# Filler matmuls in the TensorE prologue of the attention phase: their target bank, their count and the wait in front of them

A Trainium2 kernel in raw Bass, reviewed for correctness before it was run.

## The reference

~~~python
import numpy as np
import jax
import jax.numpy as jnp
def _softmax(x, axis=-1):
    return jax.nn.softmax(x, axis=axis)
def _gelu(x):
    return jax.nn.gelu(x, approximate=True)
def _silu(x):
    return jax.nn.silu(x)
def _sigmoid(x):
    return jax.nn.sigmoid(x)
def _layernorm(x, axis=-1, eps=1e-05):
    m = jnp.mean(x, axis=axis, keepdims=True)
    v = jnp.var(x, axis=axis, keepdims=True)
    return (x - m) / jnp.sqrt(v + eps)
def _scatter_add(tgt, idx, src, axis=0):
    return tgt.at[idx].add(src)
def _segment_sum(src, seg, n):
    return jax.ops.segment_sum(src, seg, n)
kernel_name = 'mk_flamingo_gated_d1_seqx_r8_055a3b'
def setup_inputs(seed: int=0):
    np.random.seed(seed)
    _w = jnp.asarray
    def _rec_inputs():
        import jax
        import jax.numpy as jnp
        _rk = jax.random.key(seed)
        x = -4.161e-06 + 1 * jax.random.normal(jax.random.fold_in(_rk, 1), (4, 256, 256), jnp.float32)
        _lenS = 256 - jax.random.randint(jax.random.fold_in(_rk, 7), (4,), 0, max(1, 256 // 4) + 1, jnp.int32)
        _lenS2 = 256 - jax.random.randint(jax.random.fold_in(_rk, 8), (4,), 0, max(1, 256 // 4) + 1, jnp.int32)
        _ctx_2048P = jax.random.normal(jax.random.fold_in(_rk, 11), (4, 16, 256), jnp.float32)
        _ctx_2048c = jax.random.dirichlet(jax.random.fold_in(_rk, 511), 0.3 * jnp.ones((16,), jnp.float32), (4, 256))
        _ctx_2048t = jnp.einsum('bsk,bkd->bsd', _ctx_2048c, _ctx_2048P)
        _ctx_2048t = _ctx_2048t * jax.lax.rsqrt(jnp.mean(jnp.square(_ctx_2048t)) + 1e-12) * 0.953939
        ctx_2048 = -0.000192764 + 0.999654 * (_ctx_2048t + 0.3 * jax.random.normal(jax.random.fold_in(_rk, 611), (4, 256, 256), jnp.float32))
        _g = jax.random.normal(jax.random.fold_in(_rk, 9001), (2, 1), jnp.float32)
        _g = jnp.sign(_g) * jnp.maximum(jnp.abs(_g), 1.0) + (_g == 0) * 1.0
        g_xattn = _g[0]
        g_ffn = _g[1]
        return (x, ctx_2048, g_xattn, g_ffn)
    x, ctx_2048, g_xattn, g_ffn = _rec_inputs()
    def _L0_xattn_setup():
        import jax, jax.numpy as jnp
        import numpy as np
        FP8_MAX = 448.0
        EPS = 1e-05
        def _fp8_roundtrip(x):
            return x.astype(jnp.float8_e4m3fn).astype(jnp.float32)
        def _div_clamp_fp8(x, scale):
            y = jnp.clip(x.astype(jnp.float32) / scale, -FP8_MAX, FP8_MAX)
            y = y.astype(jnp.bfloat16).astype(jnp.float32)
            return _fp8_roundtrip(y)
        def _ln(x, w, b):
            mu = jnp.mean(x, axis=-1, keepdims=True)
            var = jnp.mean(jnp.square(x - mu), axis=-1, keepdims=True)
            return (x - mu) * jax.lax.rsqrt(var + EPS) * w + b
        def _fp8_linear_pertensor(x, wq, w_scale, in_scale):
            xq = _div_clamp_fp8(x, in_scale)
            return jnp.einsum('bsi,oi->bso', xq * in_scale, wq) * w_scale
        def _gqa(q, k, v):
            scale = 1.0 / np.sqrt(q.shape[-1])
            scores = jnp.einsum('bsghd,btgd->bghst', q, k) * scale
            p = jax.nn.softmax(scores, axis=-1)
            return jnp.einsum('bghst,btgd->bsghd', p, v)
        key = jax.random.key(seed)
        ks = jax.random.split(key, 8)
        B, S, SC, H, NH, G, D = (2, 256, 64, 256, 16, 8, 128)
        def qw(k, out_f, in_f):
            w = jax.random.normal(k, (out_f, in_f), jnp.float32) * 0.02
            sc = jnp.max(jnp.abs(w)) / FP8_MAX
            return (_fp8_roundtrip(w / sc), sc.astype(jnp.float32))
        wq, wq_s = qw(ks[0], NH * D, H)
        wqx, wqx_s = qw(ks[1], NH * D, H)
        wk, wk_s = qw(ks[2], G * D, H)
        wv, wv_s = qw(ks[3], G * D, H)
        wproj, wp_s = qw(ks[4], H, 2 * NH * D)
        return {'hidden_states': jax.random.normal(ks[5], (B, S, H), jnp.float32), 'cond': jax.random.normal(ks[6], (B, SC, H), jnp.float32), 'ln_w': jnp.ones((H,), jnp.float32), 'ln_b': jnp.zeros((H,), jnp.float32), 'wq': wq, 'wq_scale': wq_s, 'q_in_scale': jnp.full((H,), 0.05, jnp.float32), 'wqx': wqx, 'wqx_scale': wqx_s, 'qx_in_scale': jnp.full((H,), 0.05, jnp.float32), 'wk': wk, 'wk_scale': wk_s, 'k_in_scale': jnp.full((H,), 0.05, jnp.float32), 'wv': wv, 'wv_scale': wv_s, 'v_in_scale': jnp.full((H,), 0.05, jnp.float32), 'w_kv_x': jax.random.normal(ks[7], (2 * G * D, H), jnp.float32) * 0.02, 'qln_w': jnp.ones((D,), jnp.float32), 'qln_b': jnp.zeros((D,), jnp.float32), 'kln_w': jnp.ones((D,), jnp.float32), 'kln_b': jnp.zeros((D,), jnp.float32), 'qxln_w': jnp.ones((D,), jnp.float32), 'qxln_b': jnp.zeros((D,), jnp.float32), 'kxln_w': jnp.ones((D,), jnp.float32), 'kxln_b': jnp.zeros((D,), jnp.float32), 'wproj': wproj, 'proj_w_scale': wp_s, 'proj_in_scale': jnp.asarray(0.05, jnp.float32), 'proj_smooth': jnp.full((2 * NH * D,), 0.05, jnp.float32)}
    _L0_xattn_all = _L0_xattn_setup()
    _L0_xattn_in = {k: v for k, v in _L0_xattn_all.items() if k in ('ln_w', 'ln_b', 'wq', 'wq_scale', 'q_in_scale', 'wqx', 'wqx_scale', 'qx_in_scale', 'wk', 'wk_scale', 'k_in_scale', 'wv', 'wv_scale', 'v_in_scale', 'w_kv_x', 'qln_w', 'qln_b', 'kln_w', 'kln_b', 'qxln_w', 'qxln_b', 'kxln_w', 'kxln_b', 'wproj', 'proj_w_scale', 'proj_in_scale', 'proj_smooth')}
    del _L0_xattn_all
    def _L0_ffn_setup():
        import jax, jax.numpy as jnp
        import numpy as np
        E, TOPK, H, I = (8, 2, 256, 512)
        SOFTCAP = 30.0
        key = jax.random.key(seed)
        ks = jax.random.split(key, 5)
        s = 1.0 / np.sqrt(H)
        si = 1.0 / np.sqrt(I)
        return {'hidden_states': jax.random.normal(ks[0], (4, 256, H), jnp.float32), 'w_gate': jax.random.normal(ks[1], (H, E), jnp.float32) * s, 'w1': jax.random.normal(ks[2], (E, H, I), jnp.float32) * s, 'w3': jax.random.normal(ks[3], (E, H, I), jnp.float32) * s, 'w2': jax.random.normal(ks[4], (E, I, H), jnp.float32) * si}
    _L0_ffn_all = _L0_ffn_setup()
    _L0_ffn_in = {k: v for k, v in _L0_ffn_all.items() if k in ('w_gate', 'w1', 'w3', 'w2')}
    del _L0_ffn_all
    return {'x': x, 'ctx_2048': ctx_2048, 'g_xattn': g_xattn, 'g_ffn': g_ffn, 'L0_xattn_ln_w': _L0_xattn_in['ln_w'], 'L0_xattn_ln_b': _L0_xattn_in['ln_b'], 'L0_xattn_wq': _L0_xattn_in['wq'], 'L0_xattn_wq_scale': _L0_xattn_in['wq_scale'], 'L0_xattn_q_in_scale': _L0_xattn_in['q_in_scale'], 'L0_xattn_wqx': _L0_xattn_in['wqx'], 'L0_xattn_wqx_scale': _L0_xattn_in['wqx_scale'], 'L0_xattn_qx_in_scale': _L0_xattn_in['qx_in_scale'], 'L0_xattn_wk': _L0_xattn_in['wk'], 'L0_xattn_wk_scale': _L0_xattn_in['wk_scale'], 'L0_xattn_k_in_scale': _L0_xattn_in['k_in_scale'], 'L0_xattn_wv': _L0_xattn_in['wv'], 'L0_xattn_wv_scale': _L0_xattn_in['wv_scale'], 'L0_xattn_v_in_scale': _L0_xattn_in['v_in_scale'], 'L0_xattn_w_kv_x': _L0_xattn_in['w_kv_x'], 'L0_xattn_qln_w': _L0_xattn_in['qln_w'], 'L0_xattn_qln_b': _L0_xattn_in['qln_b'], 'L0_xattn_kln_w': _L0_xattn_in['kln_w'], 'L0_xattn_kln_b': _L0_xattn_in['kln_b'], 'L0_xattn_qxln_w': _L0_xattn_in['qxln_w'], 'L0_xattn_qxln_b': _L0_xattn_in['qxln_b'], 'L0_xattn_kxln_w': _L0_xattn_in['kxln_w'], 'L0_xattn_kxln_b': _L0_xattn_in['kxln_b'], 'L0_xattn_wproj': _L0_xattn_in['wproj'], 'L0_xattn_proj_w_scale': _L0_xattn_in['proj_w_scale'], 'L0_xattn_proj_in_scale': _L0_xattn_in['proj_in_scale'], 'L0_xattn_proj_smooth': _L0_xattn_in['proj_smooth'], 'L0_ffn_w_gate': _L0_ffn_in['w_gate'], 'L0_ffn_w1': _L0_ffn_in['w1'], 'L0_ffn_w3': _L0_ffn_in['w3'], 'L0_ffn_w2': _L0_ffn_in['w2']}
def reference(x, ctx_2048, g_xattn, g_ffn, L0_xattn_ln_w, L0_xattn_ln_b, L0_xattn_wq, L0_xattn_wq_scale, L0_xattn_q_in_scale, L0_xattn_wqx, L0_xattn_wqx_scale, L0_xattn_qx_in_scale, L0_xattn_wk, L0_xattn_wk_scale, L0_xattn_k_in_scale, L0_xattn_wv, L0_xattn_wv_scale, L0_xattn_v_in_scale, L0_xattn_w_kv_x, L0_xattn_qln_w, L0_xattn_qln_b, L0_xattn_kln_w, L0_xattn_kln_b, L0_xattn_qxln_w, L0_xattn_qxln_b, L0_xattn_kxln_w, L0_xattn_kxln_b, L0_xattn_wproj, L0_xattn_proj_w_scale, L0_xattn_proj_in_scale, L0_xattn_proj_smooth, L0_ffn_w_gate, L0_ffn_w1, L0_ffn_w3, L0_ffn_w2):
    import jax
    import jax.numpy as jnp
    def _L0_xattn_ref(hidden_states, cond, ln_w, ln_b, wq, wq_scale, q_in_scale, wqx, wqx_scale, qx_in_scale, wk, wk_scale, k_in_scale, wv, wv_scale, v_in_scale, w_kv_x, qln_w, qln_b, kln_w, kln_b, qxln_w, qxln_b, kxln_w, kxln_b, wproj, proj_w_scale, proj_in_scale, proj_smooth):
        import jax, jax.numpy as jnp
        import numpy as np
        FP8_MAX = 448.0
        EPS = 1e-05
        def _fp8_roundtrip(x):
            return x.astype(jnp.float8_e4m3fn).astype(jnp.float32)
        def _div_clamp_fp8(x, scale):
            y = jnp.clip(x.astype(jnp.float32) / scale, -FP8_MAX, FP8_MAX)
            y = y.astype(jnp.bfloat16).astype(jnp.float32)
            return _fp8_roundtrip(y)
        def _ln(x, w, b):
            mu = jnp.mean(x, axis=-1, keepdims=True)
            var = jnp.mean(jnp.square(x - mu), axis=-1, keepdims=True)
            return (x - mu) * jax.lax.rsqrt(var + EPS) * w + b
        def _fp8_linear_pertensor(x, wq, w_scale, in_scale):
            xq = _div_clamp_fp8(x, in_scale)
            return jnp.einsum('bsi,oi->bso', xq * in_scale, wq) * w_scale
        def _gqa(q, k, v):
            scale = 1.0 / np.sqrt(q.shape[-1])
            scores = jnp.einsum('bsghd,btgd->bghst', q, k) * scale
            p = jax.nn.softmax(scores, axis=-1)
            return jnp.einsum('bghst,btgd->bsghd', p, v)
        b, s, _ = hidden_states.shape
        sc = cond.shape[1]
        d = qln_w.shape[0]
        nh = wq.shape[0] // d
        g = wk.shape[0] // d
        hpg = nh // g
        ln_out = _ln(hidden_states, ln_w, ln_b)
        q = _fp8_linear_pertensor(ln_out, wq, wq_scale, q_in_scale).reshape(b, s, g, hpg, d)
        q = _ln(q, qln_w, qln_b)
        k = _fp8_linear_pertensor(ln_out, wk, wk_scale, k_in_scale).reshape(b, s, g, d)
        k = _ln(k, kln_w, kln_b)
        v = _fp8_linear_pertensor(ln_out, wv, wv_scale, v_in_scale).reshape(b, s, g, d)
        core = _gqa(q, k, v).reshape(b, s, nh * d)
        qx = _fp8_linear_pertensor(ln_out, wqx, wqx_scale, qx_in_scale).reshape(b, s, g, hpg, d)
        qx = _ln(qx, qxln_w, qxln_b)
        kvx = jnp.einsum('bsi,oi->bso', cond, w_kv_x)
        kx, vx = jnp.split(kvx, 2, axis=-1)
        kx = _ln(kx.reshape(b, sc, g, d), kxln_w, kxln_b)
        vx = vx.reshape(b, sc, g, d)
        xout = _gqa(qx, kx, vx).reshape(b, s, nh * d)
        cat = jnp.concatenate([core, xout], axis=-1)
        catq = _div_clamp_fp8(cat, proj_smooth)
        return jnp.einsum('bsi,oi->bso', catq, wproj) * (proj_in_scale * proj_w_scale)
    def _L0_ffn_ref(hidden_states, w_gate, w1, w3, w2):
        import jax, jax.numpy as jnp
        import numpy as np
        E, TOPK, H, I = (8, 2, 256, 512)
        SOFTCAP = 30.0
        orig_shape = hidden_states.shape
        x = hidden_states.reshape(-1, H)
        logits = x @ w_gate
        logits = SOFTCAP * jnp.tanh(logits / SOFTCAP)
        probs = jax.nn.softmax(logits, axis=-1)
        _, idx = jax.lax.top_k(probs, TOPK)
        mask = jax.nn.one_hot(idx, E, dtype=probs.dtype).sum(-2)
        weights = probs * mask
        out = jnp.zeros_like(x)
        for e in range(E):
            h = jax.nn.silu(x @ w1[e]) * (x @ w3[e])
            out = out + h @ w2[e] * weights[:, e:e + 1]
        return out.reshape(orig_shape)
    x = x + jnp.tanh(g_xattn[0]) * _L0_xattn_ref(_layernorm(x, axis=-1), ctx_2048, L0_xattn_ln_w, L0_xattn_ln_b, L0_xattn_wq, L0_xattn_wq_scale, L0_xattn_q_in_scale, L0_xattn_wqx, L0_xattn_wqx_scale, L0_xattn_qx_in_scale, L0_xattn_wk, L0_xattn_wk_scale, L0_xattn_k_in_scale, L0_xattn_wv, L0_xattn_wv_scale, L0_xattn_v_in_scale, L0_xattn_w_kv_x, L0_xattn_qln_w, L0_xattn_qln_b, L0_xattn_kln_w, L0_xattn_kln_b, L0_xattn_qxln_w, L0_xattn_qxln_b, L0_xattn_kxln_w, L0_xattn_kxln_b, L0_xattn_wproj, L0_xattn_proj_w_scale, L0_xattn_proj_in_scale, L0_xattn_proj_smooth)
    x = x + jnp.tanh(g_ffn[0]) * _L0_ffn_ref(_layernorm(x, axis=-1), L0_ffn_w_gate, L0_ffn_w1, L0_ffn_w3, L0_ffn_w2)
    return x
_drawn_inputs = setup_inputs
def setup_inputs(seed=0):
    import zlib
    import numpy as np
    out = dict(_drawn_inputs(seed))
    spreads = {'L0_xattn_ln_w': (1.0, 0.6),
     'L0_xattn_ln_b': (0.0, 0.1),
     'L0_xattn_q_in_scale': (0.05000000074505806, 0.6),
     'L0_xattn_qx_in_scale': (0.05000000074505806, 0.6),
     'L0_xattn_k_in_scale': (0.05000000074505806, 0.6),
     'L0_xattn_v_in_scale': (0.05000000074505806, 0.6),
     'L0_xattn_qln_w': (1.0, 0.6),
     'L0_xattn_qln_b': (0.0, 0.8),
     'L0_xattn_kln_w': (1.0, 0.6),
     'L0_xattn_kln_b': (0.0, 0.8),
     'L0_xattn_qxln_w': (1.0, 0.6),
     'L0_xattn_qxln_b': (0.0, 0.773),
     'L0_xattn_kxln_w': (1.0, 0.6),
     'L0_xattn_kxln_b': (0.0, 0.8),
     'L0_xattn_proj_smooth': (0.05000000074505806, 0.2)}
    factors = {}
    for name, (base, spread) in spreads.items():
        noise = np.random.default_rng([zlib.crc32(name.encode()), seed]).standard_normal(out[name].shape)
        drawn = base * np.exp(spread * noise) if base else spread * noise
        out[name] = jnp.asarray(drawn.astype(out[name].dtype))
    for name, factor in factors.items():
        out[name] = (out[name] * factor).astype(out[name].dtype)
    return out
~~~

## The kernel before

This version passed the check below.

Parts that the change does not touch are left out, as marked.

~~~python
from collections import namedtuple
from contextlib import ExitStack
import concourse.bass as bass
from concourse import mybir
P = 128
F32, F32R = mybir.dt.float32, mybir.dt.float32r
BF16, F16, I16 = mybir.dt.bfloat16, mybir.dt.float16, mybir.dt.int16
ALU = mybir.AluOpType
ACT = mybir.ActivationFunctionType
AX = mybir.AxisListType.X
EPS = 1e-5
FP8_MAX = 448.0
GRID = 2.0 ** -8
CLIP = FP8_MAX * GRID
ROUND7 = 1.5 * 2.0 ** 23 * 2.0 ** 7
ROWS = 1.5 * 2.0 ** 23 * P
C_LNW, C_LNB, C_INS, C_HLN, C_SMOOTH, C_SCAL = 0, 2, 4, 12, 20, 52
N_COLS = 60
S_WQ, S_WQX, S_WK, S_WV, S_PROJ, S_PIN, S_GX, S_GF = range(8)
CAP = 30.0
TOP = 2
EARLY, EARLY_AT = 1184, 33416
Route = namedtuple("Route", "gate_w table ones before bias cap top top_i top_f pick chosen gap fgate bank "
                            "row_cleared e_loaded gw_loaded hat_stored sums_begun tables_cast f_gated gap_ready ranked places_set")
def attention(nc, x, ctxT, wT, wkvT, wpT, cols, eye, w_gate, tables, firsts, acc, attn_gate, ident, col, half, spare, row_norm,
              route, x_hat, out, expert_w, early, w1, w3, w2):
    B, S, H = x.shape
    T = B * S
    NT = T // P
    KT = H // P
    ST = S // P
    D = P
    G = 8
    BLK = 8 * D
    NC_C = 6
    HC = 2 * S
    es = ExitStack()
    with es:
        def sb(name, shape, dt=F32):
            return es.enter_context(nc.sbuf_tensor(name, shape, dt))
        def sem(name):
            return es.enter_context(nc.semaphore(name))
        def bank(name):
            return es.enter_context(nc.psum_tensor(name, [P, 512], F32))
# ... lines 45 to 59 left out
        QN = 2 * ST * NC_C * D
# ... lines 61 to 98 left out
        t_bank = [bank("t_0"), route.bank]
        o_bank, acc_bank = bank("o_bank"), bank("acc_bank")
        cols_loaded = sem("cols_loaded")
        x_loaded = [sem(f"x_loaded_{c}") for c in range(3)]
# ... lines 103 to 112 left out
        wp_hi_done, wp_ready = sem("wp_hi_done"), sem("wp_ready")
        pj_done, stats_ready, var_eps, rstd_ready, normq_done, normkv_done = (
            sem("pj_done"), sem("stats_ready"), sem("var_eps"), sem("rstd_ready"),
            sem("normq_done"), sem("normkv_done"))
        tq_done, aff_done, qhi_done, khi_done, ksplit_done, qsplit_done, xsplit_done = (
            sem("tq_done"), sem("aff_done"), sem("qhi_done"), sem("khi_done"), sem("ksplit_done"),
# ... lines 119 to 136 left out
        U = B * G
        CENTRED = (NC_C + 1, NC_C - 1)
        SCALES = ((0, 1, 2, 3, 4, 4, 5, None), (0, 1, 2, 3, 5, None, 7, 7))
        pt_bank, hd_bank = t_bank
        E = route.gate_w.shape[2]
        T_LANE, T_PLACE, T_BEFORE = firsts[0], firsts[4], firsts[-1]
        xnT = [start[:, b * KT * S:(b + 1) * KT * S].rearrange("p (k t) -> p k t", k=KT) for b in range(B)]
        HATS = [range(2 * b, 2 * b + 2) for b in range(B - 1)] + [range(NT - 2, NT - 1), range(NT - 1, NT)]
        RANKED = (range(0, NT - 2 * ST), range(NT - 2 * ST, NT - ST), range(NT - ST, NT))
        early_banks = ((pj_a, pj_b), s_bank, (o_bank, acc_bank), (pj_a, pj_b))
        chunks = ((0, 2), (2, 4), (4, 8))
        homes = (start[:, 0:4 * HC // 2], start[:, QN // 2:QN // 2 + 4 * HC // 2])
# ... lines 149 to 203 left out
                    sp.dma_start(w_raw[:, :, blk * D:(blk + n) * D], src[:, :, at:at + n * D]).then_inc(w_loaded, 16)
            def load_wp(g):
                for a in range(2):
                    sp.dma_start(wp_raw[:, 2 * a:2 * a + 2, :],
                                 wp_v[:, g * 2 + a * 2 * G:g * 2 + a * 2 * G + 2, :]).then_inc(wp_loaded, 16)
            def load_x(c):
                t = slice(*chunks[c])
                sp.dma_start(acc[:, t], x.rearrange("b (s p) h -> p (b s) h", p=P)[:, t]).then_inc(x_loaded[c], 16)
            def load_ctx(c):
                t = slice(chunks[c][0] * P, chunks[c][1] * P)
                sp.dma_start(ctx_raw[:, :, t], ctxT.rearrange("(k p) t -> p k t", p=P)[:, :, t]).then_inc(ctx_loaded[c], 16)
            load_x(0)
            sp.dma_start(col[:], cols).then_inc(cols_loaded, 16)
            sp.dma_start(ident[:], eye).then_inc(cols_loaded, 16)
            load_x(1)
            load_w(0)
            load_ctx(0)
            load_ctx(1)
            load_x(2)
            sp.dma_start(v0_raw, wq_v[:, :, 5 * G * D:5 * G * D + D]).then_inc(v0_loaded, 16)
            load_ctx(2)
            load_wp(0)
            for g in range(1, G):
                sp.wait_ge(w_ready, g)
                load_w(g)
                sp.wait_ge(wp_ready, g)
                load_wp(g)
            sp.dma_start(route.gate_w[:], w_gate.rearrange("(k p) e -> p k e", p=P)).then_inc(route.gw_loaded, 16)
            sp.dma_start(route.table[:], tables).then_inc(route.gw_loaded, 16)
            sp.wait_ge(w_ready, G)
            sp.dma_start(x1, x.rearrange("b (s p) h -> p (b s) h", p=P)).then_inc(x_reloaded, 16)
            def load_expert(e, some=(0, 1, 2)):
                n = KT * w1.shape[2]
                at = expert_w[:, 3 * e * n:3 * (e + 1) * n]
                for i in some:
                    w = (w1, w3, w2)[i]
                    rows = w.shape[1] // P
                    sp.dma_start(at[:, i * n:(i + 1) * n].rearrange("p (k c) -> p k c", k=rows),
                                 w[e].rearrange("(k p) c -> p k c", p=P)).then_inc(route.e_loaded, 16)
            sp.wait_ge(pj_done, 4 * U)
            for e in range(E - 1):
                load_expert(e)
            sp.wait_ge(acc_read, 4 * (G - 1))
            load_expert(E - 1, (0, 1))
            sp.wait_ge(tile_out, ST)
            load_expert(E - 1, (2,))
            sp.wait_ge(row_norm, NT)
            hat_rows = x_hat.rearrange("(t p) h -> p t h", p=P)
            sp.dma_start(hat_rows[:, 0:NT], acc[:]).then_inc(route.hat_stored, 16)
            sp.wait_ge(route.row_cleared, 1)
            sp.dma_start(hat_rows[:, NT, :], no_row).then_inc(route.hat_stored, 16)
            sp.dma_start(out.rearrange("b (s p) h -> p (b s) h", p=P), x1).then_inc(route.sums_begun, 16)
        @block.tensor
        def _(pe):
            def project_q(v, par, b, st, to=pj_a, free=None):
                n = 2 * v + st if free is None else free
                t0 = (b * ST + st) * P
                if above(n, 0):
                    pe.wait_ge(normq_done, n)
                for typ, c0 in ((0, 0), (1, 2 * D)):
                    for i, (k, part) in enumerate(((0, 0), (0, 1), (1, 0), (1, 1))):
                        m = pe.matmul(to[:, c0:c0 + 2 * D], xq[:, typ, k, t0:t0 + P],
                                      w_ring[:, par, part, k, c0:c0 + 2 * D], start=i == 0, stop=i == 3)
                m.then_inc(pj_done, 1)
            def project_kv(v, par, b, st, to=pj_b, free=None):
                n = 2 * v + st if free is None else free
                t0 = (b * ST + st) * P
                if above(n, 0):
                    pe.wait_ge(normkv_done, n)
                even, o0, o1, n = pair_of(v)
                for i, (k, part) in enumerate(((0, 0), (0, 1), (1, 0), (1, 1))):
                    pe.matmul(to[:, o0:o0 + n], xq[:, 2 if even else 3, k, t0:t0 + P],
                              w_ring[:, par, part, k, 4 * D + o0:4 * D + o0 + n], start=i == 0, stop=i == 3)
                trio = [(k, c, part) for k in range(KT) for c, part in ((ctx_hi, 0), (ctx_hi, 1), (ctx_lo, 0))]
                for i, (k, c, part) in enumerate(trio):
                    m = pe.matmul(to[:, o1:o1 + 2 * D], c[:, k, t0:t0 + P], w_ring[:, par, part, k, 4 * D + o1:6 * D + o1],
                                  start=i == 0, stop=i == len(trio) - 1)
                m.then_inc(pj_done, 1)
            def project_v0(to, half):
                for j in range(B):
                    t0 = (B * half + j) * P
                    for i, (k, part) in enumerate(((0, 0), (0, 1), (1, 0), (1, 1))):
                        m = pe.matmul(to[:, j * D:(j + 1) * D], xq[:, 3, k, t0:t0 + P], v0_w[:, part, k, :], start=i == 0, stop=i == 3)
                m.then_inc(v0_done, 1)
            def scores(u, b, a, st):
                f = 4 * u + 2 * a + st
                if st == 0 and a == 0:
                    pe.wait_ge(ksplit_done, u + 1)
                    pe.wait_ge(qsplit_done, u + 1)
                if st == 0 and a == 1:
                    pe.wait_ge(xsplit_done, u + 1)
                if above(f, 1):
                    pe.wait_ge(exp_done, f - 1)
                if f == B + 1:
                    pe.wait_ge(v0_split, 2)
                kc = home_of(b, 1) + a * S
                for h in range(2):
                    qc = home_of(b, 2 * a) + h * S + st * P
                    for i, (l, r) in enumerate(((qk_hi, qk_hi), (qk_hi, qk_lo), (qk_lo, qk_hi))):
                        m = pe.matmul(s_bank[st][:, h * S:(h + 1) * S], l[:, qc:qc + P], r[:, kc:kc + S], start=i == 0, stop=i == 2)
                m.then_inc(scores_done, 1)
            def turn_probs(u, a, st):
                f = 4 * u + 2 * a + st
                pe.wait_ge(probs_ready, f + 1)
                two = isinstance(u, int) and f > 4 * (U - 2)
                if above(f, 0):
                    pe.wait_ge(ptlo_done, f - 1 if two else f)
                if two and st == 1:
                    pe.wait_ge(normq_done, 2 * U)
                to = turned(u, a, st)
                for kt in range(ST):
                    for h in range(2):
                        c = (kt * 2 + h) * P
                        m = pe.transpose(to[:, c:c + P], probs[:, st, h * S + kt * P:h * S + (kt + 1) * P], ident[:])
                m.then_inc(pt_done, 1)
            def turn_heads(u, b, i, to=hd_bank):
                if i < 2:
                    pe.wait_ge((normq_done, normkv_done)[i], 2 * u + 2)
                if u > 0:
                    pe.wait_ge(aff_done, 3 * u + i)
                for j, blk in enumerate(((0, 1), (4, 5), (2, 3))[i]):
                    for st in range(ST):
                        c = (j * ST + st) * P
                        ahead = blk == 4 and u // B % 2 == 1
                        n = k_next[:, b, st, :] if ahead else qn[:, b % 2, st, blk * D:(blk + 1) * D]
                        m = pe.transpose(to[:, c:c + P], n, ident[:])
                m.then_inc(tq_done, 1)
            def values(u, b, a):
                pe.wait_ge(ptlo_done, 4 * u + 2 * a + 2)
                if above(2 * u + a, 0):
                    pe.wait_ge(o_read, 2 * u + a)
                vc = 0 if a else (2 if u // B % 2 == 0 else 1) * D
                trio = [(kt, l, r) for kt in range(ST) for l, r in ((v_hi, pt_hi), (v_lo, pt_hi), (v_hi, pt_lo))]
                for i, (kt, l, r) in enumerate(trio):
                    m = pe.matmul(o_bank[:], l[:, b, kt, vc:vc + D],
                                  r[:, 2 * kt:2 * kt + 2, :].rearrange("p h s -> p (h s)"),
                                  start=i == 0, stop=i == len(trio) - 1)
                m.then_inc(pv_done, 1)
            def out_project(g, par, b, u, st, to=None):
                last = to is not None
                if not last:
                    to = acc_bank[:, st * H:(st + 1) * H]
                if st == 0:
                    pe.wait_ge(cq_done, 2 * u + 2)
                    if b == 0:
                        pe.wait_ge(wp_ready, g + 1)
                    if above(u, 0) and not last:
                        pe.wait_ge(acc_read, u)
                n = 0
                for a in range(2):
                    for h in range(2):
                        for part in range(2):
                            m = pe.matmul(to,
                                          cq[:, b % 2, a, h * S + st * P:h * S + (st + 1) * P],
                                          wp_ring[:, par, part, 2 * a + h, :], start=n == 0, stop=n == 7)
                            n += 1
                if last:
                    m.then_inc(tile_out, 1)
                elif st == ST - 1:
                    m.then_inc(out_done, 1)
            def turn_input(c):
                pe.wait_ge(z_ready, c + 1)
                if c == 2:
                    pe.wait_ge(xq_y, 16)
                for k in range(KT):
                    for j, t in enumerate(range(*chunks[c])):
                        to = t_bank[c][:, (k * 2 + j) * P:(k * 2 + j + 1) * P] if c < 2 else t_bank[k][:, j * P:(j + 1) * P]
                        m = pe.transpose(to, acc[:, t, k * P:(k + 1) * P], ident[:])
                m.then_inc(zt_done, 1)
            def stay_awake(to, times):
                for _ in range(times):
                    pe.matmul(to[:, 0:P], ident[:], ident[:], start=True, stop=True)
            pe.wait_ge(cols_loaded, 32)
            turn_input(0)
            turn_input(1)
            pe.wait_ge(xq_ready, 4)
            pe.wait_ge(w_ready, 1)
            for n in range(2):
                project_q(0, 0, 0, n, early_banks[n][0], 0)
                if n == 0:
                    pe.wait_ge(ctx_split, 1)
                project_kv(0, 0, 0, n, early_banks[n][1], 0)
            pe.wait_ge(xq_ready, 8)
            pe.wait_ge(ctx_split, 2)
            project_q(1, 0, 1, 0, o_bank, 0)
            project_kv(1, 0, 1, 0, acc_bank, 0)
            turn_input(2)
            pe.wait_ge(normq_done, 1)
            stay_awake(pj_a, 11)
            turn_heads(0, 0, 0, s_bank[0])
            turn_heads(0, 0, 1, s_bank[1])
            turn_heads(0, 0, 2, pj_b)
            project_q(1, 0, 1, 1, pj_a, 1)
            scores(0, 0, 0, 0)
            scores(0, 0, 0, 1)
            pe.wait_ge(aff_done, 3)
            project_kv(1, 0, 1, 1, pj_b, 1)
            pe.wait_ge(xq_y, 20)
            pe.wait_ge(v0_ready, 1)
            project_v0(pt_bank, 0)
            pe.wait_ge(normq_done, 3)
            stay_awake(o_bank, 6)
            pe.wait_ge(v0_split, 1)
            turn_probs(0, 0, 0)
            scores(0, 0, 1, 0)
            scores(0, 0, 1, 1)
            stay_awake(o_bank, 4)
            turn_probs(0, 0, 1)
            pe.wait_ge(xq_ready, 16)
            pe.wait_ge(ctx_split, 3)
            project_q(2, 0, 2, 0, o_bank, 3)
            project_kv(2, 0, 2, 0, acc_bank, 3)
            turn_heads(1, 1, 0)
            pe.wait_ge(exp_done, 4)
            project_v0(s_bank[1], 1)
            turn_heads(1, 1, 1)
            project_q(2, 0, 2, 1, pj_a, 4)
            project_kv(2, 0, 2, 1, pj_b, 4)
            pe.wait_ge(normq_done, 5)
            values(0, 0, 0)
            turn_heads(1, 1, 2)
            def step(g, par, b):
                u = 4 * g + b
                gv, pv, bv = later(g, par, b, 2)
                bh = later(g, par, b, 1)[2]
                g1, p1, b1 = later(g, par, b, -1)
                g2, p2, b2 = later(g, par, b, -2)
                if above(u, 0):
                    turn_probs(u - 1, 1, 0)
                scores(u, b, 0, 0)
                scores(u, b, 0, 1)
                if below(u + 1):
                    turn_heads(u + 1, bh, 0)
                if below(u + 2):
                    if bv == 0:
                        pe.wait_ge(w_ready, gv + 1)
                    project_q(u + 2, pv, bv, 0)
                if above(u, 0):
                    turn_probs(u - 1, 1, 1)
                if below(u + 2):
                    project_kv(u + 2, pv, bv, 0)
                if above(u, 1):
                    out_project(g2, p2, b2, u - 2, 1)
                if below(u + 1):
                    turn_heads(u + 1, bh, 1)
                if above(u, 0):
                    values(u - 1, b1, 1)
                turn_probs(u, 0, 0)
                scores(u, b, 1, 0)
                scores(u, b, 1, 1)
                if below(u + 2):
                    project_q(u + 2, pv, bv, 1)
                turn_probs(u, 0, 1)
                if below(u + 1):
                    turn_heads(u + 1, bh, 2)
                if below(u + 2):
                    project_kv(u + 2, pv, bv, 1)
                values(u, b, 0)
                if above(u, 0):
                    out_project(g1, p1, b1, u - 1, 0)
            def turn_hat(n):
                to = (pj_a, pj_b)[n % 2]
                pe.wait_ge(row_norm, HATS[n][-1] + 1)
                if n == 0:
                    pe.wait_ge(ptlo_done, 4 * U)
                if n >= 2:
                    pe.wait_ge(xnt_ready, n - 1)
                w = len(HATS[n]) * P
                for k in range(KT):
                    for i, t in enumerate(HATS[n]):
                        m = pe.transpose(to[:, k * w + i * P:k * w + (i + 1) * P], acc[:, t, k * P:(k + 1) * P], ident[:])
                m.then_inc(xnt_turned, 1)
            def logits(n):
                pe.wait_ge(xnt_ready, n + 1)
                if n == 0:
                    pe.wait_ge(route.gw_loaded, 32)
                if n == 2:
                    pe.wait_ge(acc_read, U - 1)
                if n == 3:
                    pe.wait_ge(capped, 1)
                to = acc_bank if n == 2 else pt_bank
                for t in HATS[n]:
                    st = t % ST
                    for k in range(KT):
                        m = pe.matmul(to[:, t * E:(t + 1) * E], xnT[t // ST][:, k, st * P:(st + 1) * P], route.gate_w[:, k, :],
                                      start=k == 0, stop=k == KT - 1)
                m.then_inc(logits_done, 1)
            def rank(part):
                pe.wait_ge(chosen_ready, part + 1)
                if part == 0:
                    pe.wait_ge(route.tables_cast, 3)
                    pe.wait_ge(aff_done, 3 * U)
                if part == 1:
                    pe.wait_ge(place_chain, 1)
                if part == 2:
                    pe.wait_ge(chosen_summed, 1)
                for t in RANKED[part]:
                    to = route.bank[:, (NT + t) * E:(NT + t + 1) * E]
                    for i, v in enumerate(chosen_ahead(t)):
                        pe.matmul(to, route.ones[:], v, start=i == 0, stop=False)
                    m = pe.matmul(to, route.before[:], route.chosen[:, t, :], start=t == 0, stop=True)
                m.then_inc(counted, 1)
            def chosen_ahead(t):
                first = RANKED[2][0]
                if t < first:
                    return [route.chosen[:, i, :] for i in range(t)]
                return [chosen_sum[:]] + [route.chosen[:, i, :] for i in range(first, t)]
            steps(step)
            scores(29, 1, 0, 0)
            turn_probs(28, 1, 0)
            out_project(G - 2, 0, 3, 27, 1)
            scores(29, 1, 0, 1)
            turn_heads(30, 2, 0)
            turn_probs(28, 1, 1)
            project_q(31, 1, 3, 0)
            project_kv(31, 1, 3, 0)
            scores(29, 1, 1, 0)
            turn_probs(29, 0, 0)
            values(28, 0, 1)
            turn_heads(30, 2, 1)
            scores(29, 1, 1, 1)
            project_q(31, 1, 3, 1)
            turn_probs(29, 0, 1)
            turn_heads(30, 2, 2)
            project_kv(31, 1, 3, 1)
            scores(30, 2, 0, 0)
            values(29, 1, 0)
            turn_probs(29, 1, 0)
            out_project(G - 1, 1, 0, 28, 0)
            out_project(G - 1, 1, 0, 28, 1)
            turn_probs(29, 1, 1)
            turn_heads(31, 3, 0)
            scores(30, 2, 0, 1)
            scores(30, 2, 1, 0)
            turn_heads(31, 3, 1)
            values(29, 1, 1)
            turn_probs(30, 0, 0)
            turn_heads(31, 3, 2)
            turn_probs(30, 0, 1)
            scores(30, 2, 1, 1)
            turn_probs(30, 1, 0)
            values(30, 2, 0)
            scores(31, 3, 0, 0)
            scores(31, 3, 0, 1)
            turn_probs(30, 1, 1)
            out_project(G - 1, 1, 1, 29, 0)
            out_project(G - 1, 1, 1, 29, 1)
            scores(31, 3, 1, 0)
            values(30, 2, 1)
            turn_probs(31, 0, 0)
            scores(31, 3, 1, 1)
            turn_probs(31, 0, 1)
            values(31, 3, 0)
            turn_probs(31, 1, 0)
            out_project(G - 1, 1, 2, 30, 0)
            turn_probs(31, 1, 1)
            out_project(G - 1, 1, 2, 30, 1)
            values(31, 3, 1)
            turn_hat(0)
            turn_hat(1)
            logits(0)
            logits(1)
            out_project(G - 1, 1, 3, 31, 0, s_bank[0][:, 0:H])
            out_project(G - 1, 1, 3, 31, 1, s_bank[1][:, 0:H])
            turn_hat(2)
            rank(0)
            logits(2)
            turn_hat(3)
            turn_hat(4)
            logits(3)
            logits(4)
            rank(1)
            rank(2)
            for i, v in enumerate(chosen_ahead(NT)):
                pe.matmul(route.bank[:, 2 * NT * E:(2 * NT + 1) * E], route.ones[:], v, start=i == 0, stop=False)
            pe.matmul(route.bank[:, 2 * NT * E:(2 * NT + 1) * E], route.ones[:], route.bias[:],
                      start=False, stop=True).then_inc(route.ranked, 1)
        @block.scalar
        def _(act):
            def square_q(v, st, src=pj_a):
                act.wait_ge(pj_done, 2 * (2 * v + st) + 1)
                for j in range(4):
                    act.activation(sq_junk[:, j, :], src[:, j * D:(j + 1) * D], ACT.Square, scale=float(D) ** -0.5,
                                   accum_out=ssq[:, st, j:j + 1])
            def square_kv(v, b, st, src=pj_b):
                act.wait_ge(pj_done, 2 * (2 * v + st) + 2)
                even, _, _, n = pair_of(v)
                for j in range(3 if even else 1):
                    act.activation(sq_junk[:, 4 + j, :], src[:, j * D:(j + 1) * D], ACT.Square, scale=float(D) ** -0.5,
                                   accum_out=ssq[:, st, 4 + j:5 + j])
                if st == 0 and above(v, B - 1):
                    act.wait_ge(pv_done, 2 * v - 2 * B + 2)
                first, vs = (3 * D, D) if even else (D, D + n)
                act.copy(v_hi[:, b, st, 0:vs], src[:, first:first + vs]).then_inc(stats_ready, 1)
            def copy_v0(half, src):
                act.wait_ge(v0_done, half + 1)
                act.copy(v_hi[:, 2 * half:2 * half + 2, :, 2 * D:3 * D],
                         src[:].rearrange("p (b s d) -> p b s d", b=2, s=ST)).then_inc(v0_copied, 1)
            def exps(u, a, st):
                f = 4 * u + 2 * a + st
                act.wait_ge(max_done, f + 1)
                if above(f, 1):
                    act.wait_ge(pt_done, f - 1)
                for h in range(2):
                    e = act.activation(probs[:, st, h * S:(h + 1) * S], s_bank[st][:, h * S:(h + 1) * S], ACT.Exp,
                                       bias=nmax[:, st, h:h + 1], accum_out=psumm[:, st, h:h + 1])
                e.then_inc(exp_done, 1)
            def probs_hi(u, a, st):
# ... lines 612 to 614 left out
                act.copy(pt_hi[:, :, st * P:(st + 1) * P],
                         turned(u, a, st)[:].rearrange("p (n s) -> p n s", n=4)).then_inc(pthi_done, 1)
            def affine(u, i, src=hd_bank):
                act.wait_ge(tq_done, 3 * u + i + 1)
                at = (0, 2 * HC, HC)[i]
# ... lines 620 to 623 left out
            def smooth(g, u, a):
# ... lines 625 to 632 left out
                for h in range(2):
                    m = act.activation(y_bf[:, a, h * S:(h + 1) * S], o_bank[:, h * S:(h + 1) * S], ACT.Copy,
                                       scale=inv_smooth[:, bass.ds(g * 2 + a * 16 + h, 1)])
                m.then_inc(o_read, 1)
# ... lines 637 to 712 left out
            exps(0, 1, 1)
            square_q(2, 0, o_bank)
            square_kv(2, 2, 0, acc_bank)
            affine(1, 0)
# ... lines 717 to 821 left out
        def _(dve):
            def head_bc(r, n):
                return r.rearrange("p (n o) -> p n o", o=1).broadcast_to([P, n, D])
            def normalise_q(v, b, st, src=pj_a):
                dve.wait_ge(rstd_ready, 2 * v + st + 1)
                dve.tensor_tensor(qn[:, b % 2, st, 0:4 * D].rearrange("p (n d) -> p n d", d=D),
                                  src[:].rearrange("p (n d) -> p n d", d=D), head_bc(rstd[:, st, 0:4], 4),
                                  ALU.mult).then_inc(normq_done, 1)
            def normalise_kv(v, b, st, src=pj_b):
                dve.wait_ge(rstd_ready, 2 * v + st + 1)
# ... lines 832 to 1058 left out
            weights_lo(1, 1, 3)
            normalise_q(2, 2, 0, o_bank)
            normalise_kv(2, 2, 0, acc_bank)
            split_heads(1, 1, 0)
# ... lines 1063 to 1427 left out
def experts(nc, expert_w, early, firsts, out, acc, ident, route, x_hat, SLOTS, inner):
    NT, H = acc.shape[1:]
    E = route.gate_w.shape[2]
    KT = H // P
    I = inner
    IT = I // P
    es = ExitStack()
    with es:
        def sb(name, shape, dt=F32):
            return es.enter_context(nc.sbuf_tensor(name, shape, dt))
        def sem(name):
            return es.enter_context(nc.semaphore(name))
        def bank(name):
            return es.enter_context(nc.psum_tensor(name, [P, 512], F32))
# ... lines 1442 to 1515 left out
        QUARTER = TOP * NT // 4
# ... lines 1517 to 1532 left out
        def _(pe):
# ... lines 1534 to 1587 left out
            def find_fill():
# ... lines 1589 to 1592 left out
                m.then_inc(fill_found, 1)
            def stay_awake(times):
                for _ in range(times):
                    pe.matmul(h3_bank[1][:, 0:P], ident[:], acc[:, 0, 0:P], start=True, stop=True)
            stay_awake(10)
            pe.wait_ge(slots_known, 1)
            turn_rows(0, 0)
            stay_awake(2)
            hidden(0, 0, 0)
            rank_last()
# ... lines 1603 to 1858 left out
def block_kernel(nc, x, ctxT, wT, wkvT, wpT, cols, eye, w_gate, w1, w3, w2, tables, out):
    B, S, H = x.shape
    slots = slot_count(B * S, w1.shape[0])
    x_hat = nc.dram_tensor("x_hat", [B * S + P, H], F32).ap()
    T, E = B * S // P, w1.shape[0]
    firsts = table_columns(E, slots, TOP * T)
    es = ExitStack()
    with es:
        def sb(name, shape, dt=F32):
            return es.enter_context(nc.sbuf_tensor(name, shape, dt))
# ... lines 1869 to 1874 left out
        row_norm = es.enter_context(nc.semaphore("row_norm"))
        route = Route(
# ... lines 1877 to 1880 left out
            bank=es.enter_context(nc.psum_tensor("route_bank", [P, 512], F32)),
            **{n: es.enter_context(nc.semaphore(n)) for n in ("row_cleared", "e_loaded", "gw_loaded", "hat_stored", "sums_begun", "tables_cast", "f_gated",
                                                              "gap_ready", "ranked", "places_set")})
        home = [P, E * 3 * (H // P) * w1.shape[2]]
        with nc.sbuf_tensor("expert_w", home, F32) as expert_w:
            with nc.sbuf_tensor("early_gap", [P, EARLY_AT - home[1]], F32):
                with nc.sbuf_tensor("early", [P, EARLY], F32) as early:
# ... lines 1888 to 1897 left out
def tables(np, tokens, experts):
    middle = np.arange(P) - (P - 1) / 2.0
    earlier = np.tril(np.ones((experts, experts), np.float32), -1)
    flat = [np.arange(experts), earlier.ravel(), np.arange(slot_count(tokens, experts)) * P,
            np.tile(np.arange(0, tokens, P), 2) - tokens, middle]
    same = np.tile(np.concatenate(flat).astype(np.float32), (P, 1))
    return np.concatenate([same, middle.astype(np.float32)[:, None], np.triu(np.ones((P, P), np.float32), 1)], axis=1)
def kernel(**inputs):
# ... lines 1906 to 1936 left out
    args = [nc.dram_tensor(k, v.shape, mybir.dt.from_np(v.dtype), kind="ExternalInput").ap() for k, v in arrays.items()]
    out = nc.dram_tensor("out", i["x"].shape, F32, kind="ExternalOutput").ap()
# ... lines 1939 to 1942 left out
~~~

## The change

The prologue issues dummy identity matmuls so that TensorE stays busy, and its clock stays up, while other engines catch up. The old filler wrote `o_bank`, so it first had to wait for `normq_done` 3, the release of the early projection held there, and TensorE sat idle for that wait. The new version sends both filler bursts to `hd_bank`, drops the wait and lengthens the first burst from 6 to 8. Filling can then begin as soon as `project_v0(pt_bank, 0)` has been issued.

~~~diff
--- before.py
+++ after.py
@@ -400,15 +400,14 @@
             project_kv(1, 0, 1, 1, pj_b, 1)
             pe.wait_ge(xq_y, 20)
             pe.wait_ge(v0_ready, 1)
             project_v0(pt_bank, 0)
-            pe.wait_ge(normq_done, 3)
-            stay_awake(o_bank, 6)
+            stay_awake(hd_bank, 8)
             pe.wait_ge(v0_split, 1)
             turn_probs(0, 0, 0)
             scores(0, 0, 1, 0)
             scores(0, 0, 1, 1)
-            stay_awake(o_bank, 4)
+            stay_awake(hd_bank, 4)
             turn_probs(0, 0, 1)
             pe.wait_ge(xq_ready, 16)
             pe.wait_ge(ctx_split, 3)
             project_q(2, 0, 2, 0, o_bank, 3)
~~~

## The check

The check is the build for the chip, then a run in the instruction-level simulator with its race detector on. The run must end, and the outputs must be finite and agree with the reference within bounds. The ways it can end:

A. it passes
B. a data race: two accesses to the same memory (SBUF, PSUM or DRAM) that nothing orders, a PSUM bank conflict among them
C. a semaphore race: a wait that different increments can meet, or an increment or clear that is not ordered with a wait and can change what the wait sees
D. deadlock or hang: instructions wait on each other for ever, whether the build finds the cycle, the simulator stops, or the run times out
E. NaN or inf turns up in an output or on the way
F. wrong values: finite, but they differ from the reference by more than the check allows
G. a read of memory that was never written or still holds another tile's data, or an access out of bounds
H. the build refuses the kernel: no space, an operand or instruction that the hardware rules do not allow, or a check of the builder such as low-precision accumulation
I. the chip stops the program with an error

## The review, before the run

**What the filler does.** `stay_awake` issues `pe.matmul(to[:, 0:P], ident[:], ident[:], start=True, stop=True)`. It reads only `ident`, which `cols_loaded` 32 covers. It overwrites columns 0 to 127 of the target bank on all 128 partitions. It is a real write, so the bank must have no reader left.

**The removed wait, `normq_done` 3.** It protected `o_bank`, which holds `project_q(1, 0, 1, 0, o_bank, 0)` until the third `normalise_q` has read it. The next write to `o_bank` is now `project_q(2, 0, 2, 0, o_bank, 3)`, and its own `free=3` waits for `normq_done` 3. `project_kv(..., acc_bank, 3)` does the same with `normkv_done`. The removal is safe for `o_bank`.

**The new target, `hd_bank`.** `pt_bank, hd_bank = t_bank`, so `hd_bank` is `t_bank[1]`, the same bank as `route.bank`. Its last writer before the filler is `turn_input(2)`. For chunk 2 that function uses `t_bank[k][:, j * P:(j + 1) * P]`. The k=0 half of four token tiles therefore fills `pt_bank`, and the k=1 half fills all 512 columns of `hd_bank`. Filler columns 0 to 127 are the k=1 half of token tile 4.

**Who reads that data, and when.** The scaling reads are in omitted lines, but the counts fix their shape.
- `turn_input(2)` waits for `xq_y` 16 before it reuses both banks. That fits eight reads (four input types by two k) for each of chunks 0 and 1.
- Chunk 2 then adds eight more, to 24.
- `project_v0(pt_bank, 0)` overwrites `t_bank[0]` after `xq_y` 20, and that version passed. Counts 17 to 20 must therefore be the k=0 reads of `pt_bank`, which leaves 21 to 24 as the k=1 reads of `hd_bank`.
- `xq_ready` agrees: 4, 8, then 16, which is eight steps for chunk 2.

**What orders the filler after reads 21 to 24.** Before the first burst TensorE has waited for `xq_y` 20, `v0_ready` 1, `aff_done` 3, `ksplit_done` 1 and `qsplit_done` 1. None of these names the k=1 reads. If `aff_done` 3 already implied them, the later `xq_y` 20 would be redundant.

In the old code `pe.wait_ge(xq_ready, 16)`, which covers those reads, stands before `turn_heads(1, 1, 0)`. Both bursts now sit in front of that line. The prologue also sends `turn_heads(0, 0, ...)` to `s_bank` and `pj_b` instead of the default `hd_bank`, which suggests that this bank is still occupied.

**Consequence.** TensorE can write the bank while another engine still has up to four reads of it to make. The Trainium skill's PSUM page says a TensorE write and a ScalarE or VectorE access to one bank and quadrant at the same time collide, and the hardware does not arbitrate. If a read came late it would see an identity block in place of normalised input, so the quantised input of tile 4 would be wrong. The race detector should object first, because no semaphore orders the pair.

**Second burst.** `v0_split` 1, `probs_ready` 1, `xsplit_done` 1 and `exp_done` come before it. None of them visibly covers `xq_y` 24 either.

**Checked and found safe.**
- Deadlock: a wait was removed and none added, and the filler increments nothing.
- Semaphore counts are unchanged.
- Shapes and dtypes match the earlier filler calls.
- `turn_heads(1, 1, 0)` overwrites all of `hd_bank` with transposes before `affine(1, 0)` reads it, so filler does not leak there.
- The routing use of `route.bank` comes much later.
- `turn_probs(0, 0, 0)` keeps its `v0_split` wait, and `scores(0, 0, 1, *)` keep their `exp_done` and `xsplit_done` waits.

**Least trusted place.** `stay_awake(hd_bank, 8)` behind only `pe.wait_ge(xq_y, 20)`. It could be safe only if an omitted line puts the k=1 reads before a semaphore already waited on, such as `v0_ready`.

Chances: A 11%, B 82%, C 1%, D 1%, E 1%, F 3%, G 1%, H 0%, I 0%.

Forecast: B.

## The result

The version failed with a data race.

~~~text
PsumBankConflict: PSUM bank conflict (core 0): Activation READ(route_bank) and the earlier PE WRITE(route_bank) both use PSUM bank 0, partitions 0-31, and nothing orders them: the earlier instruction is PE instruction #147 and engine Activation is only synchronized with PE instructions through #139. Two engines may not access one 2048-byte PSUM bank within the same 32-partition quadrant at the same time, reads included and whether or not their bytes overlap (here partitions 0-127 on PE and 0-127 on Activation): the bank is one single-ported RAM per partition and the hardware does not arbitrate. On trn2 the NEFF runs to completion and NRT reports TRAINIUM_NC_ERROR_TYPE_PSUM_COLLISION (NRT_EXEC_COMPLETED_WITH_ERR, code 1004), a colliding read can return corrupted data and a colliding Activation or DVE write is mostly dropped; measured for every pairing of a PE write, an Activation read or write and a DVE read or write in one block, clean across quadrants and across banks. Order the two with a semaphore wait, or put them on different banks. (neuron-cc's scheduler fences such pairs, in a pass concourse does not run; Tile serializes the accesses to each PSUM bank.)
Prior Instruction I-339 :  PE Matmult out=[dt.float32@route_bank_set:[[512, 128], [1, 128]]] in=[dt.float32@ident_set:[[128, 128], [1, 128]], dt.float32@ident_set:[[128, 128], [1, 128]]] start_tensor_calc=True stop_tensor_calc=True tile_size=(128, 128) tile_position=(0, 0) 
Current Instruction I-5153 : ACT Activation wait:S[xq_ready]>=9 out=[dt.bfloat16@y_bf_set:[[1024, 128], [1, 512]]] in=[dt.float32@route_bank_set:[[512, 128], [1, 512]], dt.float32@in_shift_set+1:[[8, 128], [1, 1]], dt.float32@in_scale_set+1:[[8, 128], [1, 1]], 0] func=ActivationFunctionType.Identity  update:S[xq_y]++1
~~~

## The repair

A later version passed the same check. Against the failing version:

~~~diff
--- before.py
+++ after.py
@@ -395,24 +395,25 @@
             turn_heads(0, 0, 2, pj_b)
             project_q(1, 0, 1, 1, pj_a, 1)
             scores(0, 0, 0, 0)
             scores(0, 0, 0, 1)
             pe.wait_ge(aff_done, 3)
             project_kv(1, 0, 1, 1, pj_b, 1)
             pe.wait_ge(xq_y, 20)
             pe.wait_ge(v0_ready, 1)
             project_v0(pt_bank, 0)
-            stay_awake(hd_bank, 8)
+            pe.wait_ge(normq_done, 3)
+            stay_awake(o_bank, 5)
             pe.wait_ge(v0_split, 1)
             turn_probs(0, 0, 0)
             scores(0, 0, 1, 0)
             scores(0, 0, 1, 1)
-            stay_awake(hd_bank, 4)
+            stay_awake(o_bank, 4)
             turn_probs(0, 0, 1)
             pe.wait_ge(xq_ready, 16)
             pe.wait_ge(ctx_split, 3)
             project_q(2, 0, 2, 0, o_bank, 3)
             project_kv(2, 0, 2, 0, acc_bank, 3)
             turn_heads(1, 1, 0)
             pe.wait_ge(exp_done, 4)
             project_v0(s_bank[1], 1)
             turn_heads(1, 1, 1)
~~~

## Which parts matter

Each of these was run through the same check:

- only the part of the repair at lines 404 to 404 (from `stay_awake(hd_bank, 8)`) of the failing version: passed the check
- only the part of the repair at lines 409 to 409 (from `stay_awake(hd_bank, 4)`) of the failing version: failed with a data race, as before

## Why

**The fault.** `stay_awake(hd_bank, 8)` writes a PSUM bank whose contents another engine has still to read. `pt_bank, hd_bank = t_bank` and `t_bank = [bank("t_0"), route.bank]` make `hd_bank` the `route_bank` of the message.

**What the bank holds.** For chunk 2, `turn_input` writes `t_bank[k][:, j * P:(j + 1) * P]`. So `route_bank` holds the k=1 half of token tiles 4 to 7 across all 512 columns. The reader in the message is ScalarE. It takes 512 columns of `route_bank` with one column each of `in_scale` and `in_shift`, at offset 1, and adds one to `xq_y`. Each partition's input-scale row depends on k, and chunk 1 mixed both k in one bank, so a 512-column read with a single scale column belongs to chunk 2.

**Which write it met.** The TensorE calls can be counted, one instruction per matmul or transpose:
- `turn_input(0)` and `turn_input(1)`: 8.
- Two `project_q` (8 each) and two `project_kv` (10 each) in the loop: 44.
- The third pair: 62.
- `turn_input(2)`: 70.
- `stay_awake(pj_a, 11)`: 81.
- Three `turn_heads`, 4 each: 93.
- `project_q`: 101.
- Two `scores`, 6 each: 113.
- `project_kv`: 123.
- `project_v0(pt_bank, 0)`, 16: 139.

So #139 is the `project_v0` matmul that increments `v0_done`, and the eight fillers are #140 to #147. The message names #147, the last of the first burst, and says that ScalarE is synchronized only through #139.

**Why nothing orders them.** Before the burst TensorE waits for `xq_y` 20, which lets it reuse `pt_bank`. It does not wait for the remaining chunk 2 reads, those of `route_bank`. A wait that covers those reads, `pe.wait_ge(xq_ready, 16)`, comes later in code order.

**The data is at risk too.** The read is ordered after #139, and the fillers follow #139 with no wait between. The tool calls the filler the earlier access. Columns 0 to 127, tile 4's k=1 half, would then hold an identity block.

**What the repair does.** The part at line 404 alone passed. It puts the first burst back on `o_bank` and restores `pe.wait_ge(normq_done, 3)`. That wait keeps the filler off `o_bank` until the third `normalise_q` has read the projection from `project_q(1, 0, 1, 0, o_bank, 0)`. This is a cure: the filler no longer touches live data, and the bank it does touch has been released.

The part at line 409 alone still failed as before. With line 404 repaired, the second burst may stay on `hd_bank`. No race of the second burst shows once line 404 is repaired. The count of 5 is not needed for correctness, because the passing version before the change used 6.

**What is not settled.** What orders the second burst after the `route_bank` reads is not visible. It could be `v0_split`, `probs_ready`, the `exp_done` and `xsplit_done` waits, or the restored `normq_done` wait itself. A first burst kept on `hd_bank` behind a wait for all eight chunk 2 reads would be ordered after them, but whether those reads themselves wait for TensorE work behind the burst, which would be a deadlock, is in omitted lines (not run). A first burst on `o_bank` without `normq_done` 3 was not run either.

## On a chip

Yes, it would do harm. The Trainium skill's page on PSUM says that a TensorE write overlapping a ScalarE access to the same bank and quadrant raises a collision error at status 1004 and mostly gives the reader wrong data. Even without an overlap in time, the code shows the filler replacing tile 4's k=1 columns with an identity block if it lands before the read, which would give wrong values.

## The review in hindsight

The review was right. The deciding step was to identify `hd_bank` as `t_bank[1]`, find its last writer in `turn_input(2)`, and read `xq_y` 20 as covering only the k=0 reads of `pt_bank`. The message names that bank and a ScalarE read that increments `xq_y`.

One point left open is the second burst. The review says "None of them visibly covers `xq_y` 24 either" and "Both bursts now sit in front of that line". Both hold for the code as printed. The run of the line 404 part alone shows that the second burst on `hd_bank` passes the check once the first is back on `o_bank` behind `normq_done` 3.

The review also left the values at "If a read came late". That the ScalarE read is ordered after the last `project_v0` matmul, which the fillers follow with no wait, became known only from the message.

## What to carry to other kernels

A dummy matmul is a real PSUM write. When filler moves to another bank, resolve the bank's aliases, find its last writer, and check that every reader of that data is covered by a wait standing before the filler in code order. A partial count such as `xq_y` 20 may release one bank of a pair and not the other. Dropping a wait because the old bank no longer needs it says nothing about the new bank.
